# Two transformer layers: cross, gated and linear attention, quantised linear, mixture

A Trainium2 kernel in raw Bass, and a series of changes to it. Each change is traced through the code, then its result is given.

The kernel keeps the rows in `X`, a transposed copy in `XT`, and runs each layer stage as a function over raw engine queues that are ordered by counting semaphores. In `l1_cross_attention`, `step` runs `NI` = 16 times, 14 of them in `nc.Fori`, and handles one batch's context. Its `use` passes each PSUM product through a ring of four banks: PE fills and adds to `ring`, ACT writes a rounded high half and adds to `ring_a`, DVE writes the remainder and adds to `ring_v`, with `USES` = 20 counts per step. `logits` forms scores from `QB` and `KTb` on banks 4 and 5, DVE and ACT turn them into probabilities, and `attend` multiplies these with `Vb` into banks 6 and 7. Pool refills `QB` for the next step in `q_blocks`, which counts its copies on `qblk`, once `score` shows that the step's scores are formed.

## The inputs

The reference program's inputs, by name, type and shape:

~~~text
x: float32 [16, 64, 512]
ctx_1024: float32 [16, 512, 512]
mask_1xSxS2_ff0: float32 [1, 64, 512]
mask_1x1xSxS2_fk1: float32 [1, 1, 64, 512]
L0_xattn_kernel_q: float32 [512, 512]
L0_xattn_bias_q: float32 [512]
L0_xattn_kernel_k: float32 [512, 512]
L0_xattn_bias_k: float32 [512]
L0_xattn_kernel_v: float32 [512, 512]
L0_xattn_bias_v: float32 [512]
L0_attn_conv_w: float32 [512, 4]
L0_attn_Wq: float32 [512, 256]
L0_attn_Wkg: float32 [512, 256]
L0_attn_Wv: float32 [512, 512]
L0_attn_Wg: float32 [512, 512]
L0_attn_bg: float32 [512]
L0_attn_Wout: float32 [512, 512]
L0_attn_aug_balance: float32 [256]
L0_ffn_weight: float32 [512, 512]
L0_ffn_bias: float32 [512]
L1_xattn_Wq: float32 [512, 512]
L1_xattn_bq: float32 [512]
L1_xattn_Wk: float32 [512, 512]
L1_xattn_bk: float32 [512]
L1_xattn_Wv: float32 [512, 512]
L1_xattn_bv: float32 [512]
L1_xattn_Wo: float32 [512, 512]
L1_xattn_bo: float32 [512]
L1_attn_Wq: float32 [512, 512]
L1_attn_bq: float32 [512]
L1_attn_Wk: float32 [512, 512]
L1_attn_bk: float32 [512]
L1_attn_Wv: float32 [512, 512]
L1_attn_bv: float32 [512]
L1_ffn_wi: float32 [2048, 512]
L1_ffn_bi: float32 [2048]
L1_ffn_wo: float32 [512, 2048]
L1_ffn_bo: float32 [512]
L1_ffn_lora_A: float32 [8, 16, 512]
L1_ffn_lora_B: float32 [8, 2048, 16]
L1_ffn_gate_w: float32 [8, 512]
L1_ffn_gate_b: float32 [8]
~~~

## The kernel

This version passes the check below. Parts that the changes do not touch are left out, as marked.

~~~python
from contextlib import ExitStack
import concourse.bass as bass
from concourse import mybir
F32 = mybir.dt.float32
F32R = mybir.dt.float32r
I32 = mybir.dt.int32
ALU = mybir.AluOpType
ACT = mybir.ActivationFunctionType
AX = mybir.AxisListType
P = 128
NI, NP, D = 16, 64, 512
NK = 512
C = D // P
KT = NK // P
ROWS = NI * NP
G = ROWS // P
PG = NP // G
N2 = ROWS // 512
EPS = 1e-5
GH, GDK, GDV = 16, 16, 32
GATE_NORM = 16.0
DECAY_CLAMP = 43.0
XH, XD = 16, 32
XPAIRS = XH // 2
FF, E, R = 2048, 8, 16
FT = FF // P
def after(engine, *ticks):
    for sem, value in ticks:
        engine.wait_ge(sem, value)
class Count:
    def __init__(self, sem, amount=1):
        self.sem, self.amount, self.n = sem, amount, 0
    def mark(self, ins):
        ins.then_inc(self.sem, self.amount)
        self.n += 1
        return (self.sem, self.n * self.amount)
    def now(self):
        return (self.sem, self.n * self.amount)
class Steps:
    def __init__(self, sem, per, first=0):
        self.sem, self.per, self.first = sem, per, first
    def mark(self, ins):
        ins.then_inc(self.sem, 1)
    def at(self, i, j=None):
        return (self.sem, i * self.per + self.first + (self.per if j is None else j))
def build(nc, a, out):
    ctx = ExitStack()
    names = [0]
    def sem(name):
        return ctx.enter_context(nc.semaphore(name))
    def sb(stack, name, shape, dt=F32):
        return stack.enter_context(nc.sbuf_tensor(name, shape, dt))
    pe, dve, act, pool, sp = nc.tensor, nc.vector, nc.scalar, nc.gpsimd, nc.sync
    with ctx:
        bank = ctx.enter_context(nc.psum_tensor("bank", [P, 8, 512], F32))
        X = sb(ctx, "X", [P, G, D])
        XT = sb(ctx, "XT", [P, C, ROWS])
        W = sb(ctx, "W", [P, 7, C, D])
# ... lines 59 to 62 left out
        def open_spare(tag):
            spare["stack"] = ExitStack()
            spare["W"] = sb(spare["stack"], f"W_{tag}", [P, 2, C, D])
        def slot(n):
            return W[:, n, :, :] if n < 7 else spare["W"][:, n - 7, :, :]
        open_spare("early")
        tpe, tdve, tact, tpool = (Count(sem(n)) for n in ("pe_done", "dve_done", "act_done", "pool_done"))
        def load(dst, src, name, engine=None):
            s = Count(sem(f"ld_{name}"), 16)
            return s.mark((engine or sp).dma_start(dst, src))
        def chain(count, engine, ins):
            t = count.mark(ins)
            after(engine, t)
            return t
        def v(ins):
            return chain(tdve, dve, ins)
# ... lines 79 to 82 left out
        def wload(n, name, dram=None, chunks=C, cols=D, lo=0):
            src = a[name] if dram is None else dram
            return load(slot(n)[:, 0:chunks, lo:lo + cols], src.rearrange("(c p) n -> p c n", p=P), f"{name}")
# ... lines 86 to 95 left out
        def pcol(name, c):
            return vecT[:, col[name] + c:col[name] + c + 1]
# ... lines 98 to 107 left out
        vec_ok = tact.mark(act.copy(vecT[:, 0:nvec], bank[:, 7, 0:nvec]))
        def transpose_weight(src, dst, free_bank, scale=1.0):
            done = None
            for c in range(C):
# ... lines 112 to 122 left out
        def batch_of(T, i, n=1):
            return T.rearrange("f c (g i p) -> f c g i p", g=G, i=NI)[:, :, :, i, :]
        def layer_norm_T(stack, tag, order, x_ready, xn, quantise=None):
# ... lines 126 to 168 left out
            return turned[-1], turned[-2], normed[-1]
        def project_T(w, src, m_tiles, evacuate, ready, banks=(0, 1, 2, 3)):
            after(pe, *ready)
            taken = []
            u = 0
            for m in range(m_tiles):
                for n in range(N2):
                    b = banks[u % len(banks)]
                    if u >= len(banks):
                        after(pe, taken[u - len(banks)])
                    for c in range(C):
                        ins = pe.matmul(bank[:, b, :], w[:, c, m * P:(m + 1) * P], src[:, c, n * 512:(n + 1) * 512],
                                        start=(c == 0), stop=(c == C - 1))
                    t = tpe.mark(ins)
                    taken.append(evacuate(m, n, bank[:, b, :], t, u))
                    u += 1
            return taken
        def add_rows(w, src, ready, bias_ok, banks=(0, 1, 2, 3)):
            after(pe, *ready)
            taken = []
# ... lines 189 to 199 left out
        def bias_rows(stack, name, ready):
            row = sb(stack, f"row_{name}", [P, D])
            t = load(row[:], a[name].rearrange("(o n) -> o n", o=1).to_broadcast([P, D]), f"row_{name}")
            after(pool, t, *ready)
            for g in range(G):
                last = tpool.mark(pool.tensor_tensor(X[:, g, :], X[:, g, :], row[:], ALU.add))
            return last
        def l0_cross_attention():
            ph = ExitStack()
            with ph:
# ... lines 210 to 218 left out
                def load_pair(j, u, step):
                    sp.dma_start(raw[:, u, :, :, :].rearrange("p b k f -> p (b k) f"),
                                 a["ctx_1024"].rearrange("(j b) (k p) f -> j p (b k) f", b=2, p=P)[j]
                                 ).then_inc(raw_s[u], 16)
# ... lines 223 to 234 left out
                    def take_q(m, n, psum, t, u):
                        dst = qT[:, m, n * 512:(n + 1) * 512]
                        after(dve, t)
                        return tdve.mark(dve.tensor_scalar(dst, psum, pcol("L0_xattn_bias_q", m), None, ALU.add))
                    q_ok = project_T(W[:, 0, :, :], XT, C, take_q, (w_q0, *xt_ok))
                    def take_q2(m, n, psum, t, u):
                        after(act, t)
                        return tact.mark(act.mul(q2T[:, m, n * 512:(n + 1) * 512], psum, -scale))
# ... lines 243 to 290 left out
                def stage_q(j, u):
                    ring_q = pool.tensor_copy(qs[:, u, :, :], q2T[:, :, bass.ds(j * P, P)])
                    staged.mark(ring_q)
                def pair(j, u, step, more, load_more):
                    after(pe, ring_v.at(j), ring_a.at(j), staged.at(j))
                    for b in range(2):
# ... lines 297 to 350 left out
        def l0_gated_attention():
            ph = ExitStack()
            with ph:
# ... lines 354 to 359 left out
                V = sb(ph, "V", [P, G, D])
# ... lines 361 to 398 left out
                def take_qk(m, n, psum, t, u):
                    eng, cnt, cp = (dve, tdve, dve.tensor_copy) if u % 2 else (act, tact, act.copy)
                    after(eng, t)
                    return cnt.mark(cp(XT[:, m, n * 512:(n + 1) * 512], psum))
# ... lines 403 to 510 left out
                def stage_group(g):
                    g0 = bass.ds(g, 1)
                    if not (isinstance(g, int) and g == 0):
                        after(pool, amm.at(g - 1))
                    stage.mark(pool.tensor_copy(Ks[:].unsqueeze(2), Kd[:, :, g0, :]))
                    stage.mark(pool.tensor_copy(qks[:].unsqueeze(2), qk[:, :, g0, :]))
                    for q4 in range(4):
                        stage.mark(pool.tensor_tensor(
                            Qm[:, 4 * q4:4 * q4 + 4, :],
                            Qd[:, q4 // 2, g0, :].broadcast_to([P, 4, P]),
                            hmask[:, 4 * (q4 % 2):4 * (q4 % 2) + 4].unsqueeze(2).broadcast_to([P, 4, P]), ALU.mult))
                def mix(g):
                    g0 = bass.ds(g, 1)
                    after(pe, stage.at(g))
                    if not (isinstance(g, int) and g == 0):
# ... lines 526 to 528 left out
                    amm.mark(ins)
                    for q4 in range(4):
                        amm.mark(pe.matmul(bank[:, q4, :], Ks[:, q4 // 2, :],
                                           Qm[:, 4 * q4:4 * q4 + 4, :].rearrange("f h r -> f (h r)"), start=True, stop=True))
                    after(dve, amm.at(g, 1))
                    asb.mark(dve.tensor_copy(wrow[:], bank[:, 5, 0:GH]))
                    for q4 in range(4):
                        after(dve, amm.at(g, 2 + q4))
                        asb.mark(dve.tensor_tensor(Am[:, 4 * q4:4 * q4 + 4, :],
                                                   bank[:, q4, :].rearrange("s (h r) -> s h r", h=4),
                                                   cmask[:].unsqueeze(1).broadcast_to([P, 4, P]), ALU.mult))
                    after(dve, asb.at(g, 1))
# ... lines 541 to 543 left out
                def attend(g):
                    after(pe, asb.at(g))
                    for h in range(GH):
                        q4, own = h // 4, h % 4
                        ins = pe.matmul(bank[:, q4, own * P:(own + 1) * P], Am[:, h, :],
                                        V[:, bass.ds(g, 1), q4 * P:(q4 + 1) * P].rearrange("p o d -> p (o d)"),
                                        start=True, stop=True)
                    omm.mark(ins)
                    after(dve, omm.at(g), sig.at(g))
                    def d_(j, ins):
                        chn.mark(ins)
                        after(dve, chn.at(g, j))
                    for own in range(4):
                        cut = lambda ap: ap.rearrange("p (q h d) -> p q h d", q=4, h=4)[:, :, own, :]
                        col0 = own * P + own * GDV
                        d_(1 + own, dve.tensor_tensor(cut(o[:]), bank[:, 0:4, col0:col0 + GDV], cut(wv[:]), ALU.add))
                    d_(5, dve.tensor_reduce(mom[:, 0, :], heads(o[:]), AX.X, ALU.add))
                    d_(6, dve.tensor_scalar(mom[:, 0, :], mom[:, 0, :], 1.0 / GDV, None, ALU.mult))
                    d_(7, dve.tensor_tensor(heads(o[:]), heads(o[:]), over(mom[:, 0, :]), ALU.subtract))
                    after(act, chn.at(g, 7))
                    sqr.mark(act.activation(sq[:], o[:], ACT.Square))
# ... lines 565 to 568 left out
                    rst.mark(pool.tensor_tensor(mom[:, 1, :], mom[:, 1, :], half[:], ALU.pow))
                    ynm.mark(dve.tensor_tensor(o[:], o[:], sg[:, bass.ds(g, 1), :].rearrange("p o d -> p (o d)"), ALU.mult))
                    after(dve, ynm.at(g, 1), rst.at(g))
                    ynm.mark(dve.tensor_tensor(heads(o[:]), heads(o[:]), over(mom[:, 1, :]), ALU.mult))
                def project(g):
# ... lines 574 to 577 left out
                    after(act, ytm.at(g))
                    ytc.mark(act.copy(yT[:], bank[:, 6, :].rearrange("f (c r) -> f c r", c=C)))
                    after(pe, ytc.at(g))
                    for c in range(C):
                        ins = pe.matmul(bank[:, 7, :], yT[:, c, :], slot(7)[:, c, :], start=(c == 0), stop=(c == C - 1))
                    prj.mark(ins)
                    after(dve, prj.at(g))
                    xg = X[:, bass.ds(g, 1), :].rearrange("p o d -> p (o d)")
                    xad.mark(dve.tensor_tensor(xg, xg, bank[:, 7, :], ALU.add))
                def group(g, more):
                    mix(g)
                    if more:
                        stage_group(g + 1)
                    if not (isinstance(g, int) and g == 0):
                        project(g - 1)
                    attend(g)
# ... lines 594 to 601 left out
        MAGIC = 1.5 * 2.0 ** 23 / 8
        def quantise(src, scratch, amax, inv, ready):
            n = src.shape[1]
            blocks = src.rearrange("p g (b k) -> p (g b) k", k=32)
            nb = n * (D // 32)
            wide = lambda ap: ap.unsqueeze(2).broadcast_to([P, nb, 32])
            eb = scratch.rearrange("p (b k) -> p b k", k=32)
            flat_s = src.rearrange("p g d -> p (g d)")
            after(dve, *ready)
            v(dve.tensor_reduce(amax, blocks, AX.X, ALU.max, apply_absolute_value=True))
# ... lines 612 to 616 left out
            v(dve.scalar_tensor_tensor(out=flat_s, in0=flat_s, scalar=-2.0 ** -21, in1=scratch, op0=ALU.add, op1=ALU.add))
            v(dve.tensor_tensor(flat_s, flat_s, scratch, ALU.subtract))
            return v(dve.tensor_tensor(blocks, blocks, wide(amax), ALU.mult))
        def l0_quantised_linear():
            ph = ExitStack()
            with ph:
# ... lines 623 to 628 left out
                for s, name in enumerate(("L1_xattn_Wq", "L1_xattn_Wk", "L1_xattn_Wv", "L1_xattn_Wo")):
                    w_x[name] = wload(s, name)
                wq_ok = quantise(slot(8), scratch[:], amax[:], inv[:], (w_raw,))
                after(pe, wq_ok)
                wd_ok, _ = transpose_weight(slot(8), wdT, 4)
                def q_rows(x, normed):
                    first = quantise(x[:, 0:4, :], scratch[:], amax[:], inv[:], (normed[3],))
                    second = quantise(x[:, 4:8, :], scratch[:], amax[:], inv[:], (normed[7],))
                    return [first] * 4 + [second] * 4
                xt_ok = layer_norm_T(ph, "n3", "tile", tdve.now(), xn, q_rows)
                b_ok = bias_rows(ph, "L0_ffn_bias", (xt_ok[2],))
                return add_rows(wdT, XT, (*xt_ok, wd_ok), b_ok)
        w_x = {}
        def l1_cross_attention():
            ph = ExitStack()
            with ph:
                raw = slot(4)
                PR = W[:, 5:7, :, :].rearrange("p s c n -> p (s c) n")
                qT = W[:, 1:3, :, :].rearrange("p s c n -> p (s c n)").rearrange("p (c n) -> p c n", c=C)
                Wkv = sb(ph, "Wkv", [P, 2, 2, C, D], F32R)
                ctxT = sb(ph, "ctxT4", [P, 2, C, NK], F32R)
                KTb = sb(ph, "KTb", [P, 2, C, NK], F32R)
                Vb = sb(ph, "Vb", [P, 2, KT, D], F32R)
                QB = sb(ph, "QB", [P, 2, XPAIRS, P], F32R)
                PT = sb(ph, "PT", [P, 2, 2, KT, 2, P], F32R)
                q_low = [slot(0).rearrange("p c n -> p (c n)").rearrange("p (c n) -> p c n", c=2),
                         sb(ph, "q_low", [P, 2, ROWS])]
                mask = sb(ph, "mask4", [P, NK])
                low = sb(ph, "low4", [P, XPAIRS])
                total = sb(ph, "total4", [P, XPAIRS])
                carrier = sb(ph, "carrier", [P, 4])
                scale = float(XD) ** -0.5
                raw_s = sem("raw4_in")
                def load_context(i):
                    sp.dma_start(raw[:], a["ctx_1024"].rearrange("i (k p) f -> i p k f", p=P)[i]).then_inc(raw_s, 16)
                load_context(0)
                zero_ok = tpool.mark(pool.memset(carrier[:], 0.0))
                after(act, zero_ok)
                m_in = [load(mask[h * NP:(h + 1) * NP, :], a["mask_1x1xSxS2_fk1"][0, 0], f"mask4_{h}", act) for h in range(2)]
                after(dve, *m_in)
                mask_ok = v(dve.tensor_scalar(mask[:], mask[:], 1e9, None, ALU.mult))
                qb_zero = tpool.mark(pool.memset(QB[:].bitcast(F32), 0.0))
                for n, name in enumerate(("L1_xattn_Wk", "L1_xattn_Wv")):
                    after(act, w_x[name])
                    t = tact.mark(act.copy(Wkv[:, 0, n, :, :], W[:, 1 + n, :, :]))
                    after(dve, t)
                    w_split = tdve.mark(dve.tensor_tensor(Wkv[:, 1, n, :, :], W[:, 1 + n, :, :],
                                                          Wkv[:, 0, n, :, :].bitcast(F32), ALU.subtract))
                xn = PR.rearrange("p j n -> p (j n)").rearrange("p (g d) -> p g d", g=G)
                xt_ok = layer_norm_T(ph, "n4", "batch", tdve.now(), xn)
                b_ok = bias_rows(ph, "L1_xattn_bo", (xt_ok[2],))
                def take_q(m, n, psum, t, u):
                    after(dve, t, w_split)
                    return tdve.mark(dve.tensor_scalar(qT[:, m, n * 512:(n + 1) * 512], psum,
                                                       pcol("L1_xattn_bq", m), -scale, ALU.add, ALU.mult))
                q_ok = project_T(W[:, 0, :, :], XT, C, take_q, (w_x["L1_xattn_Wq"], *xt_ok))
                for c in range(C):
                    q_c, low_c = qT[:, c, :], q_low[c // 2][:, c % 2, :]
                    after(act, q_ok[-1])
                    after(dve, tact.mark(act.copy(low_c.bitcast(F32R), q_c)))
                    t = v(dve.tensor_tensor(low_c, q_c, low_c, ALU.subtract))
                    after(pool, t)
                    q_split = tpool.mark(pool.tensor_tensor(q_c, q_c, low_c, ALU.subtract))
                oT = XT
                after(pe, w_split, q_ok[-1])
                AHEAD, USES = 12, 20
                ring = sem("c_ring")
                ring_a = sem("c_ring_a")
                ring_v = sem("c_ring_v")
                def use(i, k, fill, high, low_half, view=lambda x: x, bias=None, free=True):
                    b = bank[:, k % 4, :]
                    n = i * USES + (k + 1)
                    if free:
                        after(pe, (ring_v, i * USES + (k - 3)))
                    fill(b).then_inc(ring, 1)
                    after(act, (ring, n))
                    (act.copy(high, view(b)) if bias is None else
                     act.activation(high, b, ACT.Identity, bias=bias)).then_inc(ring_a, 1)
                    after(dve, (ring_a, n))
                    rounded = high.bitcast(F32)
                    (dve.tensor_tensor(low_half, view(b), rounded, ALU.subtract) if bias is None else
                     dve.scalar_tensor_tensor(out=low_half, in0=b, scalar=bias, in1=rounded, op0=ALU.add,
                                              op1=ALU.subtract)).then_inc(ring_v, 1)
                def out_of_ring(i, k):
                    return (ring_v, i * USES + (k + 1))
                def product(dst, stationary, moving, steps):
                    passes = [(s_, x, y) for s_ in range(steps) for x, y in ((0, 0), (0, 1), (1, 0))]
                    for n, (s_, x, y) in enumerate(passes):
                        ins = pe.matmul(dst, stationary(x, s_), moving(y, s_), start=(n == 0), stop=(n == len(passes) - 1))
                    return ins
                def context_T(i, k0, c, first=False):
                    def fill(b):
                        for k in range(KT):
                            ins = pe.transpose(b[:, k * P:(k + 1) * P], raw[:, k, c * P:(c + 1) * P], ident[:])
                        return ins
                    use(i, k0 + c, fill, ctxT[:, 0, c, :], ctxT[:, 1, c, :], free=not first)
                def keys_T(i, k0, m):
                    if m == 0:
                        after(pe, out_of_ring(i, k0 - 1))
                    use(i, k0 + m, lambda b: product(b, lambda h, c: Wkv[:, h, 0, c, m * P:(m + 1) * P],
                                                     lambda h, c: ctxT[:, h, c, :], C),
                        KTb[:, 0, m, :], KTb[:, 1, m, :], bias=pcol("L1_xattn_bk", m))
                def value_rows(i, k0, k):
                    use(i, k0 + k, lambda b: product(b, lambda h, c: ctxT[:, h, c, k * P:(k + 1) * P],
                                                     lambda h, c: Wkv[:, h, 1, c, :], C),
                        Vb[:, 0, k, :], Vb[:, 1, k, :])
                score = Steps(sem("c_score"), XPAIRS)
                lowest = Steps(sem("c_low"), XPAIRS)
                expd = Steps(sem("c_exp"), XPAIRS)
                recip = Steps(sem("c_recip"), XPAIRS)
                normed = Steps(sem("c_norm"), XPAIRS)
                qblk = Steps(sem("c_qblk"), 12)
                av = Steps(sem("c_av"), 1)
                avc_v = Steps(sem("c_avc_v"), 2)
                avc_a = Steps(sem("c_avc_a"), 2)
                def q_blocks(i):
                    n = 0
                    for q4 in range(4):
                        r = slice(32 * q4, 32 * q4 + 32)
                        block = lambda h: QB[r, h, q4 // 2::2, NP * (q4 % 2):NP * (q4 % 2) + NP]
                        for dst, src in ((block(0), qT[r, :, bass.ds(i * NP, NP)]),
                                         (block(1)[:, 0:2, :], q_low[0][r, :, bass.ds(i * NP, NP)]),
                                         (block(1)[:, 2:4, :], q_low[1][r, :, bass.ds(i * NP, NP)])):
                            if n:
                                after(pool, qblk.at(i, n))
                            qblk.mark(pool.tensor_copy(dst, src))
                            n += 1
                def softmax_tail(i, j):
                    after(dve, expd.at(i, j + 1))
                    recip.mark(dve.reciprocal(total[:, j:j + 1], total[:, j:j + 1]))
                    after(dve, recip.at(i, j + 1))
                    normed.mark(dve.tensor_scalar(PR[:, j, :], PR[:, j, :], total[:, j:j + 1], None, ALU.mult))
                def logits(i, j):
                    if j >= 2:
                        after(pe, lowest.at(i, j - 1))
                    score.mark(product(bank[:, 4 + j % 2, :], lambda h, _: QB[:, h, j, :],
                                       lambda h, _: KTb[:, h, j // 2, :], 1))
                    after(dve, score.at(i, j + 1))
                    if j >= 2:
                        softmax_tail(i, j - 2)
                    else:
                        dve.memset(carrier[:, j:j + 1], 0.0)
                    lowest.mark(dve.tensor_tensor_reduce(out=PR[:, j, :], in0=bank[:, 4 + j % 2, :], in1=mask[:], scale=1.0,
                                                         scalar=3.0e38, op0=ALU.add, op1=ALU.min,
                                                         accum_out=low[:, j:j + 1]))
                    after(act, lowest.at(i, j + 1))
                    expd.mark(act.activation(PR[:, j, :], PR[:, j, :], ACT.Exp, bias=low[:, j:j + 1], scale=-1.0,
                                             accum_out=total[:, j:j + 1]))
                def probabilities_T(i, k0, j):
                    after(pe, normed.at(i, j + 1))
                    def fill(b):
                        for k in range(KT):
                            ins = pe.transpose(b[:, k * P:(k + 1) * P], PR[:, j, k * P:(k + 1) * P], ident[:])
                        return ins
                    m = j // 2
                    use(i, k0 + j, fill, PT[:, m % 2, 0, :, j % 2, :], PT[:, m % 2, 1, :, j % 2, :],
                        view=lambda b: b.rearrange("p (k r) -> p k r", k=KT))
                def attend(i, k0, m):
                    after(pe, out_of_ring(i, k0 + 2 * m + 1))
                    return product(bank[:, 6 + m // 2, (m % 2) * 256:(m % 2) * 256 + 256],
                                   lambda h, k: Vb[:, h, k, m * P:(m + 1) * P],
                                   lambda h, k: PT[:, m % 2, h, k, :, :].rearrange("p j r -> p (j r)"), KT)
                def step(i, more, load_more):
                    act.activation(carrier[:, 3:4], carrier[:, 2:3], ACT.Exp)
                    after(pe, qblk.at(i), out_of_ring(i, 7))
                    for k in range(KT):
                        logits(i, k)
                        value_rows(i, KT + C, k)
                    k0 = AHEAD
                    if more:
                        after(pe, (raw_s, (i + 2) * 16))
                        for c in range(C):
                            context_T(i, k0, c)
                        if load_more:
                            after(sp, (ring, i * USES + (k0 + C)))
                            load_context(i + 2)
                    logits(i, 4)
                    logits(i, 5)
                    if more:
                        keys_T(i, k0 + C, 0)
                    logits(i, 6)
                    logits(i, 7)
                    if more:
                        after(pool, score.at(i))
                        q_blocks(i + 1)
                        keys_T(i, k0 + C, 1)
                    softmax_tail(i, XPAIRS - 2)
                    softmax_tail(i, XPAIRS - 1)
                    if more:
                        keys_T(i, k0 + C, 2)
                        keys_T(i, k0 + C, 3)
                        k0 += 8
                    for m in range(C + 1):
                        if m < C:
                            probabilities_T(i, k0, 2 * m)
                            probabilities_T(i, k0, 2 * m + 1)
                        if m == 1:
                            after(pe, out_of_ring(i, AHEAD - 1))
                        if m >= 1:
                            ins = attend(i, k0, m - 1)
                    av.mark(ins)
                    for q4 in range(4):
                        r = slice(32 * q4, 32 * q4 + 32)
                        src = bank[r, 6:8, :].rearrange("f b (m n) -> f (b m) n", m=2)[:, :, NP * q4:NP * q4 + NP]
                        src = src.rearrange("f m (g p) -> f m g p", g=G)
                        dst = batch_of(oT[r, :, :], i)
                        if q4 % 2:
                            after(act, av.at(i))
                            avc_a.mark(act.copy(dst, src))
                        else:
                            after(dve, av.at(i))
                            avc_v.mark(dve.tensor_copy(dst, src))
                after(pool, qb_zero, b_ok, q_split)
                q_blocks(0)
                after(pe, (raw_s, 16))
                for c in range(C):
                    context_T(0, 0, c, first=True)
                after(sp, (ring, C))
                load_context(1)
                for m in range(C):
                    keys_T(0, C, m)
                with nc.Fori(0, NI - 2) as i:
                    step(i, True, True)
                step(NI - 2, True, False)
                step(NI - 1, False, False)
                after(dve, avc_v.at(NI - 1), avc_a.at(NI - 1))
                for c in range(C):
                    bv_ok = tdve.mark(dve.tensor_scalar(oT[:, c, :], oT[:, c, :], pcol("L1_xattn_bv", c), None, ALU.add))
                return add_rows(W[:, 3, :, :], oT, (bv_ok, w_x["L1_xattn_Wo"]), b_ok)
        def l1_linear_attention():
            ph = ExitStack()
            with ph:
                w_in = [wload(4 + n, f"L1_attn_W{'qkv'[n]}") for n in range(3)]
                bq = sb(ph, "bq5", [P, D])
                bq_in = load(bq[:], a["L1_attn_bq"].rearrange("(o n) -> o n", o=1).to_broadcast([P, D]), "bq5", act)
                wT = sb(ph, "wT5", [P, 3, C, D])
                kT = sb(ph, "kT5", [P, C, ROWS])
                vT = sb(ph, "vT5", [P, C, ROWS])
                V = sb(ph, "V5", [P, NI // 2, D])
                q = sb(ph, "q5", [P, D])
                qT = sb(ph, "qT5", [P, C, P])
                at = sb(ph, "at5", [P, P])
                block = sb(ph, "block5", [P, P])
                low = sb(ph, "low5", [P, 2])
                ext = sb(ph, "ext5", [P, 2, NI])
                scale = float(D) ** -0.5
                chain(tpool, pool, pool.memset(block[:], 0.0))
                for h in range(2):
                    blk_ok = chain(tpool, pool, pool.memset(block[h * NP:(h + 1) * NP, h * NP:(h + 1) * NP], 1.0))
                after(pe, *w_in)
                wt_ok = None
                for n in range(3):
                    wt_ok, _ = transpose_weight(W[:, 4 + n, :, :], wT[:, n, :, :], 4, scale=-1.0 if n == 0 else 1.0)
                    after(pe, wt_ok)
                load_mixture_out(wt_ok)
# ... lines 884 to 887 left out
                def softmax_positions(T, m, bias_name, factor):
                    def take(_, n, psum, t, u):
                        after(act, t)
                        return tact.mark(act.activation(T[:, m, n * 512:(n + 1) * 512], psum, ACT.Identity,
                                                        bias=pcol(bias_name, m)))
                    return take
                def softmax_over_positions(T, m, ready, factor, slot):
                    seg = T[:, m, :].rearrange("f (i p) -> f i p", i=NI)
                    wide = ext[:, slot, :].unsqueeze(2).broadcast_to([P, NI, NP])
                    after(dve, *ready)
                    v(dve.tensor_reduce(ext[:, slot, :], seg, AX.X, ALU.max))
                    t = v(dve.tensor_tensor(seg, seg, wide, ALU.subtract))
                    after(act, t)
                    t = tact.mark(act.activation(T[:, m, :], T[:, m, :], ACT.Exp))
                    after(dve, t)
                    v(dve.tensor_reduce(ext[:, slot, :], seg, AX.X, ALU.add))
                    v(dve.reciprocal(ext[:, slot, :], ext[:, slot, :]))
                    if factor != 1.0:
                        v(dve.tensor_scalar(ext[:, slot, :], ext[:, slot, :], factor, None, ALU.mult))
                    return v(dve.tensor_tensor(seg, seg, wide, ALU.mult))
                after(pe, *xt_ok, wt_ok)
# ... lines 909 to 911 left out
                for T, n_w, name, factor in ((vT, 2, "L1_attn_bv", 1.0), (kT, 1, "L1_attn_bk", scale)):
                    for m in range(C):
                        halves = []
                        for n in range(N2):
# ... lines 916 to 921 left out
                            after(act, tpe.mark(ins))
                            taken.append(tact.mark(act.activation(T[:, m, n * 512:(n + 1) * 512], bank[:, b, :],
                                                                  ACT.Identity, bias=pcol(name, m))))
                            halves.append(taken[-1])
# ... lines 926 to 929 left out
                for j in range(NI // 2):
# ... lines 931 to 935 left out
                    after(act, tpe.mark(ins))
                    rows.append(tact.mark(act.copy(V[:, j, :], bank[:, b, :])))
                oT = vT
                after(pe, soft[-1], taken[-1], *rows[-2:])
                after(dve, blk_ok)
                prev = None
                for j in range(NI // 2):
# ... lines 943 to 949 left out
                    if prev is not None:
                        after(dve, prev["qT"])
                    q_free = v(dve.tensor_tensor_reduce(out=q[:], in0=bank[:, 0, :], in1=bq[:], scale=1.0, scalar=3.0e38,
                                                        op0=ALU.add, op1=ALU.min, accum_out=low[:, 0:1]))
                    after(act, q_free)
                    t = tact.mark(act.activation(q[:], q[:], ACT.Exp, bias=low[:, 0:1], scale=-1.0, accum_out=low[:, 1:2]))
                    after(dve, t)
                    v(dve.reciprocal(low[:, 1:2], low[:, 1:2]))
# ... lines 958 to 962 left out
                    after(act, qt_pe)
                    t = tact.mark(act.copy(qT[:], bank[:, 1, :].rearrange("f (c r) -> f c r", c=C)))
                    after(pe, t)
                    for c in range(C):
                        ins = pe.matmul(bank[:, 2, 0:P], kT[:, c, cols], qT[:, c, :], start=(c == 0), stop=(c == C - 1))
                    t = tpe.mark(ins)
                    after(dve, t)
                    t = v(dve.tensor_tensor(at[:], bank[:, 2, 0:P], block[:], ALU.mult))
                    after(pe, t)
                    for c in range(C):
# ... lines 973 to 975 left out
                    for b in range(2):
                        src = bank[:, 3, :].rearrange("f (c b g p) -> f c b g p", c=C, b=2, g=G)[:, :, b, :, :]
                        o_ok = v(dve.tensor_copy(batch_of(oT[:], 2 * j + b), src))
                    prev = {"q": q_free, "qT": qt_pe}
                after(pe, o_ok)
                added = []
# ... lines 982 to 991 left out
        def load_mixture_out(ready):
            after(sp, ready)
            src = a["L1_ffn_wo"].rearrange("(c p) f -> c p f", p=P)
            for c in range(C):
                w_m.append(load(slot(4 + c).rearrange("p c n -> p (c n)"), src[c], f"ffn_wo_{c}"))
        def l1_mixture():
            ph = ExitStack()
            with ph:
                wi = W[:, 0:4, :, :].rearrange("p s c n -> p (s c) n")
                wi_in = load(wi, a["L1_ffn_wi"].rearrange("(t p) k -> p t k", p=P), "ffn_wi")
                wo = [slot(4 + c).rearrange("p c n -> p (c n)") for c in range(C)]
                small = slot(8)[:, 0:2, :]
                lb = sb(ph, "lb6", [P, FT, E, R])
# ... lines 1005 to 1016 left out
                BT = sb(ph, "BT", [P, FF])
                AT = sb(ph, "AT", [P, C, P])
# ... lines 1019 to 1023 left out
                S = sb(ph, "S6", [P, G, E])
                T = sb(ph, "T6", [P, G, E])
# ... lines 1026 to 1094 left out
                evac = []
                def turn(parts, dst):
                    nonlocal u
                    b = u % 4
                    if u >= 4:
                        after(pe, evac[u - 4])
                    for k, part in enumerate(parts):
                        ins = pe.transpose(bank[:, b, k * P:(k + 1) * P], part, ident[:])
                    after(act, tpe.mark(ins))
                    evac.append(tact.mark(act.copy(dst, bank[:, b, :])))
                    u += 1
# ... lines 1106 to 1131 left out
                def hidden(n, f, u):
                    b = u % 4
                    cols = slice(n * 512, (n + 1) * 512)
                    if u >= 4:
                        after(pe, relu2[u - 4])
                    for c in range(C):
                        pe.matmul(bank[:, b, :], wiT[:, c, f * P:(f + 1) * P], XT[:, c, cols], start=(c == 0), stop=False)
                    t = tpe.mark(pe.matmul(bank[:, b, :], BT[:, f * P:(f + 1) * P], z1[:, cols], start=False, stop=True))
                    after(act, t)
                    if u >= 2:
                        after(act, joined[u - 2])
                    relu1.append(tact.mark(act.activation(h1[:, u % 2, :], bank[:, b, :], ACT.Relu, bias=pcol("L1_ffn_bi", f))))
                def second(n, f, u):
                    b = u % 4
                    cols = slice(n * 512, (n + 1) * 512)
                    after(pe, relu1[u])
                    t = tpe.mark(pe.matmul(bank[:, b, :], BT[:, f * P:(f + 1) * P], z2[:, cols], start=False, stop=True,
                                           skip_group_check=True))
                    after(dve, t)
                    if u >= 2:
                        after(dve, produced[u - 2])
                    relu2.append(v(dve.tensor_scalar(h2[:, u % 2, :], bank[:, b, :], pcol("L1_ffn_bi", f), 0.0, ALU.add, ALU.max)))
                    joined.append(tdve.mark(dve.tensor_tensor(h2[:, u % 2, :], h2[:, u % 2, :], h1[:, u % 2, :], ALU.add)))
# ... lines 1155 to 1179 left out
        def store(x_ok):
            after(sp, x_ok, *w_m)
            s_out = Count(sem("st_out"), 16)
            for i in range(NI):
                t = s_out.mark(sp.dma_start(out[i].rearrange("(g p) f -> p g f", p=PG), X[i * PG:(i + 1) * PG, :, :]))
            after(sp, t)
# ... lines 1186 to 1196 left out
LAST = 6
_INS = ['x', 'ctx_1024', 'mask_1xSxS2_ff0', 'mask_1x1xSxS2_fk1',
# ... lines 1199 to 1205 left out
def kernel(**inputs):
# ... lines 1207 to 1212 left out
    for name in _INS:
        arr = _np.ascontiguousarray(inputs[name])
        arrays[f"in_{name}_dram"] = arr
        aps[name] = nc.dram_tensor(f"in_{name}_dram", arr.shape, _mybir.dt.from_np(arr.dtype),
                                   kind="ExternalInput").ap()
    out = nc.dram_tensor("out_0_dram", (NI, NP, D), F32, kind="ExternalOutput").ap()
# ... lines 1219 to 1222 left out
~~~

## The check

Each version is built for the chip and then run in the instruction-level simulator with its race detector on. The run must end, and the outputs must be finite and agree with the reference within bounds. A version can fail by a data race (a PSUM bank conflict among them), a semaphore race, a deadlock, NaN or inf, wrong values, a read of memory that it has not written, or a refusal by the build. The simulator fills memory that was never written with NaN and refuses most reads of bytes that still belong to an earlier tile.

## Change 1, to the kernel above

~~~diff
--- before.py
+++ after.py
@@ -789,16 +789,16 @@
                                    lambda h, k: Vb[:, h, k, m * P:(m + 1) * P],
                                    lambda h, k: PT[:, m % 2, h, k, :, :].rearrange("p j r -> p (j r)"), KT)
                 def step(i, more, load_more):
-                    act.activation(carrier[:, 3:4], carrier[:, 2:3], ACT.Exp)
                     after(pe, qblk.at(i), out_of_ring(i, 7))
-                    for k in range(KT):
-                        logits(i, k)
-                        value_rows(i, KT + C, k)
                     k0 = AHEAD
                     if more:
                         after(pe, (raw_s, (i + 2) * 16))
-                        for c in range(C):
-                            context_T(i, k0, c)
+                        context_T(i, k0, 0)
+                        context_T(i, k0, 1)
+                        logits(i, 0)
+                        context_T(i, k0, 2)
+                        logits(i, 1)
+                        context_T(i, k0, 3)
                         if load_more:
                             after(sp, (ring, i * USES + (k0 + C)))
                             load_context(i + 2)
~~~

The change rewrites the start of `step`: it drops the dummy Exp, the four `value_rows` calls and the loop over `logits`, and interleaves `logits(i, 0)` and `logits(i, 1)` with the `context_T` calls. Two things are to be checked: whether every `ring_v` count waited for in `use` is still reached with `USES` at 20, and whether each step still issues all `XPAIRS` calls of `logits`.

`use` lets PE fill for use `k` once `ring_v` reaches `i * USES + (k - 3)`, and each use adds one to `ring`, `ring_a` and `ring_v`. Before the loop `context_T` takes uses 0 to 3 and `keys_T` uses 4 to 7, so `ring_v` stops at 8. Uses 8 to 11 belonged to `value_rows`, and `AHEAD` = 12 and `USES` = 20 still count them. The first fill of step 0 is now `context_T(i, k0, 0)`, use 12, for which PE waits until `ring_v` is 9.

The ninth count can come only from DVE's instruction for use 12, which waits for `ring_a` at 13. ACT's copy before it waits for `ring` at 13. `ring` stands at 8, and its next increment is the fill that PE holds back. PE waits for DVE, DVE for ACT, and ACT for PE.

The remaining `logits` calls are 0, 1, 4, 5, 6 and 7, six of the eight that `score.at(i)` counts, and four when `more` is false. That is a second fault, but PE meets `context_T` before any `logits`, so the ring stops it first.

Verdict: it deadlocks.

Result: the version deadlocked.

~~~text
DeadlockException: Deadlock detected!
simulate(): machine quiescent with 15 timeline(s) still parked — deadlock:
  Core 0: PE waits for DVE, DVE waits for ACT, ACT waits for PE.
  The program has branches, so an instruction said to be still to come may never run.
  Core 0: PE is stuck at I-2625 (Matmult, kernel.py:722): c_ring_v (Sem163) is 8 and must be >= 9. DVE I-2640 (TensorTensor, kernel.py:709) would add 1, but DVE is stuck at it; 39 more instructions would add to it.
  Core 0: DVE is stuck at I-2640 (TensorTensor, kernel.py:709): c_ring_a (Sem162) is 8 and must be >= 13. ACT I-2634 (TensorCopy, kernel.py:705) would add 1, but ACT is stuck at it; 39 more instructions would add to it.
  Core 0: ACT is stuck at I-2634 (TensorCopy, kernel.py:705): c_ring (Sem161) is 8 and must be >= 13. PE I-2628 (Matmult, kernel.py:7
~~~

## Change 2, to the kernel above

~~~diff
--- before.py
+++ after.py
@@ -790,10 +790,11 @@
                                    lambda h, k: PT[:, m % 2, h, k, :, :].rearrange("p j r -> p (j r)"), KT)
                 def step(i, more, load_more):
                     act.activation(carrier[:, 3:4], carrier[:, 2:3], ACT.Exp)
-                    after(pe, qblk.at(i), out_of_ring(i, 7))
                     for k in range(KT):
+                        value_rows(i, KT + C, k)
+                        if k == 0:
+                            after(pe, qblk.at(i), out_of_ring(i, 7))
                         logits(i, k)
-                        value_rows(i, KT + C, k)
                     k0 = AHEAD
                     if more:
                         after(pe, (raw_s, (i + 2) * 16))
~~~

The change issues `value_rows` before `logits` in each pass of the first loop of `step`, and moves the wait on `qblk` and `out_of_ring(i, 7)` behind the first `value_rows`. Two things are to be checked: whether the `ring_v` wait inside `use` alone covers the first `value_rows`' reads of `ctxT`, and whether `Vb` is overwritten only after the previous step's `attend` has read it.

`value_rows(i, KT + C, 0)` is use 8, so `use` holds PE until `ring_v` is `i * USES + 5`. DVE adds each `ring_v` count after waiting for the same count of `ring_a`, so one count covers ACT's high half and DVE's low half. In step 0, `ctxT` comes from uses 0 to 3, counts 1 to 4. In later steps it comes from uses 12 to 15 of the step before, whose last count is `(i - 1) * 20 + 16`, or `i * 20 - 4`. Both lie under the wait. On PE, `QB` and `KTb` are read only by `logits`, which stays behind the moved wait.

`Vb` is written in `use` by ACT, after `ring` reaches `i * USES + 9`, and then by DVE, after `ring_a` does. That `ring` count rides on the last matmul of the value product, which PE issues behind every `attend` of step `i - 1`. The Trainium skill's page "TensorE: Matmul & The Clock Gate" states that matmuls start and complete in program order. The old `Vb` has therefore been read before either half is overwritten.

Verdict: it passes the check.

Result: the version passed the check.

## Change 3, to the kernel above

~~~diff
--- before.py
+++ after.py
@@ -746,13 +746,12 @@
                     for q4 in range(4):
                         r = slice(32 * q4, 32 * q4 + 32)
                         block = lambda h: QB[r, h, q4 // 2::2, NP * (q4 % 2):NP * (q4 % 2) + NP]
-                        for dst, src in ((block(0), qT[r, :, bass.ds(i * NP, NP)]),
-                                         (block(1)[:, 0:2, :], q_low[0][r, :, bass.ds(i * NP, NP)]),
-                                         (block(1)[:, 2:4, :], q_low[1][r, :, bass.ds(i * NP, NP)])):
-                            if n:
-                                after(pool, qblk.at(i, n))
-                            qblk.mark(pool.tensor_copy(dst, src))
-                            n += 1
+                        q_i = qT[r, :, bass.ds(i * NP, NP)]
+                        if q4:
+                            after(pool, qblk.at(i, 2 * q4))
+                        qblk.mark(pool.tensor_copy(block(0), q_i))
+                        after(pool, qblk.at(i, 2 * q4 + 1))
+                        qblk.mark(pool.tensor_tensor(block(1), q_i, block(0).bitcast(F32), ALU.subtract))
                 def softmax_tail(i, j):
                     after(dve, expd.at(i, j + 1))
                     recip.mark(dve.reciprocal(total[:, j:j + 1], total[:, j:j + 1]))
~~~

The change makes `q_blocks` compute the low half of `QB` by subtracting `block(0)` from `qT`, in place of copying it from `q_low`, with two marks per `q4`. Two things are to be checked: whether `qT` still holds the unsplit queries when `q_blocks` reads it, and whether the marks on `qblk` per step add up to the count that `Steps` was given.

The splitting loop before the steps still runs. It writes a rounded copy of the query into `low_c`, turns that into the remainder, and then `q_c` becomes `q_c` minus `low_c`. After `q_split`, `qT` holds only the rounded part. `block(1)`, formed as `q_i` minus `block(0)`, is then the difference between a rounded value and its own copy, so the low half of the query is lost.

`q_blocks(0)` already writes such a low half, but no score is formed from it, because of the counts. `q_blocks` now marks `qblk` twice for each of four `q4`, eight marks, while the kernel still has `qblk = Steps(sem("c_qblk"), 12)`. The waits inside `q_blocks(0)` ask for at most 7 and pass, and Pool leaves `qblk` at 8. In step 0, `after(pe, qblk.at(i), out_of_ring(i, 7))` asks for 12.

More marks can come only from `q_blocks(i + 1)`, and Pool stands before it at `after(pool, score.at(i))`, needing eight scores. `score` is 0, since every `logits` lies behind PE's wait. PE waits for Pool and Pool for PE.

Verdict: it deadlocks.

Result: the version deadlocked.

~~~text
DeadlockException: Deadlock detected!
simulate(): machine quiescent with 10 timeline(s) still parked — deadlock:
  Core 0: PE waits for PL, PL waits for PE.
  The program has branches, so an instruction said to be still to come may never run.
  Core 0: PE is stuck at I-6307 (FusedRegOps, just before kernel.py:717): c_qblk (Sem169) is 8 and must be >= 12. PL I-2950 (TensorCopy, kernel.py:752) would add 1, but comes 1 instruction after I-6317, where PL is stuck; 15 more instructions would add to it.
  Core 0: PL is stuck at I-6317 (FusedRegOps, just before kernel.py:752): c_score (Sem164) is 0 and must be >= 8. PE I-2612 (Matmult, kernel.py:717) would add 1, but comes 3 instructions after I-6307, where PE is stuck; 23 more instructions would add to it.
[cut]
~~~

## Change 4, on top of change 2

~~~diff
--- before.py
+++ after.py
@@ -789,7 +789,7 @@
                                    lambda h, k: Vb[:, h, k, m * P:(m + 1) * P],
                                    lambda h, k: PT[:, m % 2, h, k, :, :].rearrange("p j r -> p (j r)"), KT)
                 def step(i, more, load_more):
-                    act.activation(carrier[:, 3:4], carrier[:, 2:3], ACT.Exp)
+                    act.activation(carrier[:, 2:3], carrier[:, 2:3], ACT.Exp)
                     for k in range(KT):
                         value_rows(i, KT + C, k)
                         if k == 0:
~~~

The change makes the dummy Exp at the head of `step` write `carrier[:, 2:3]`, the column it reads, instead of `carrier[:, 3:4]`. Two things are to be checked: whether the values that build up in `carrier[:, 2:3]` over the `NI` steps stay harmless to the check, and whether each step's read of that column is ordered after the previous step's write.

Pool zeroes `carrier[:]` once, and ACT waits on `zero_ok` before it goes on. `step` runs `NI` = 16 times, 14 in `nc.Fori` and two after it. Each run's first ACT instruction now replaces column 2 by its own exponential. The column goes 0, then 1, 2.72, 15.2 and about 3.8e6 after four steps. The fifth step takes the exponential of 3.8e6, far past the fp32 range, and writes inf to all 128 partitions. In the version it starts from, column 2 stayed 0 and column 3 received 1 every time.

Between two of these Exps in a loop trip, ACT executes 20 ring uses and eight row Exps, each behind a wait on PE or DVE. The Trainium skill's page "VectorE: DVE Perf Modes" reports stale same-engine reads for consecutive instructions with no semaphore between them, which is not the case here. Each step therefore reads the previous step's value, and the growth is as computed.

Nothing else in `l1_cross_attention` reads column 2, so a chip's output would be unharmed, but the check refuses this activation when it produces inf.

Verdict: it produces NaN or inf.

Result: the version produced NaN or inf.

~~~text
NonfiniteError: dt.float32@carrier_set+2:[[4, 128], [1, 1]]_acted has 128 nonfinite elements, 100%
~~~

## Change 5, on top of change 2

~~~diff
--- before.py
+++ after.py
@@ -651,12 +651,10 @@
                 Vb = sb(ph, "Vb", [P, 2, KT, D], F32R)
                 QB = sb(ph, "QB", [P, 2, XPAIRS, P], F32R)
                 PT = sb(ph, "PT", [P, 2, 2, KT, 2, P], F32R)
-                q_low = [slot(0).rearrange("p c n -> p (c n)").rearrange("p (c n) -> p c n", c=2),
-                         sb(ph, "q_low", [P, 2, ROWS])]
                 mask = sb(ph, "mask4", [P, NK])
                 low = sb(ph, "low4", [P, XPAIRS])
                 total = sb(ph, "total4", [P, XPAIRS])
-                carrier = sb(ph, "carrier", [P, 4])
+                carrier = sb(ph, "carrier", [P, 3])
                 scale = float(XD) ** -0.5
                 raw_s = sem("raw4_in")
                 def load_context(i):
@@ -682,13 +680,6 @@
                     return tdve.mark(dve.tensor_scalar(qT[:, m, n * 512:(n + 1) * 512], psum,
                                                        pcol("L1_xattn_bq", m), -scale, ALU.add, ALU.mult))
                 q_ok = project_T(W[:, 0, :, :], XT, C, take_q, (w_x["L1_xattn_Wq"], *xt_ok))
-                for c in range(C):
-                    q_c, low_c = qT[:, c, :], q_low[c // 2][:, c % 2, :]
-                    after(act, q_ok[-1])
-                    after(dve, tact.mark(act.copy(low_c.bitcast(F32R), q_c)))
-                    t = v(dve.tensor_tensor(low_c, q_c, low_c, ALU.subtract))
-                    after(pool, t)
-                    q_split = tpool.mark(pool.tensor_tensor(q_c, q_c, low_c, ALU.subtract))
                 oT = XT
                 after(pe, w_split, q_ok[-1])
                 AHEAD, USES = 12, 20
@@ -737,22 +728,20 @@
                 expd = Steps(sem("c_exp"), XPAIRS)
                 recip = Steps(sem("c_recip"), XPAIRS)
                 normed = Steps(sem("c_norm"), XPAIRS)
-                qblk = Steps(sem("c_qblk"), 12)
+                qblk = Steps(sem("c_qblk"), 8)
                 av = Steps(sem("c_av"), 1)
                 avc_v = Steps(sem("c_avc_v"), 2)
                 avc_a = Steps(sem("c_avc_a"), 2)
                 def q_blocks(i):
-                    n = 0
                     for q4 in range(4):
                         r = slice(32 * q4, 32 * q4 + 32)
                         block = lambda h: QB[r, h, q4 // 2::2, NP * (q4 % 2):NP * (q4 % 2) + NP]
-                        for dst, src in ((block(0), qT[r, :, bass.ds(i * NP, NP)]),
-                                         (block(1)[:, 0:2, :], q_low[0][r, :, bass.ds(i * NP, NP)]),
-                                         (block(1)[:, 2:4, :], q_low[1][r, :, bass.ds(i * NP, NP)])):
-                            if n:
-                                after(pool, qblk.at(i, n))
-                            qblk.mark(pool.tensor_copy(dst, src))
-                            n += 1
+                        q_i = qT[r, :, bass.ds(i * NP, NP)]
+                        if q4:
+                            after(pool, qblk.at(i, 2 * q4))
+                        qblk.mark(pool.tensor_copy(block(0), q_i))
+                        after(pool, qblk.at(i, 2 * q4 + 1))
+                        qblk.mark(pool.tensor_tensor(block(1), q_i, block(0).bitcast(F32), ALU.subtract))
                 def softmax_tail(i, j):
                     after(dve, expd.at(i, j + 1))
                     recip.mark(dve.reciprocal(total[:, j:j + 1], total[:, j:j + 1]))
@@ -789,7 +778,7 @@
                                    lambda h, k: Vb[:, h, k, m * P:(m + 1) * P],
                                    lambda h, k: PT[:, m % 2, h, k, :, :].rearrange("p j r -> p (j r)"), KT)
                 def step(i, more, load_more):
-                    act.activation(carrier[:, 3:4], carrier[:, 2:3], ACT.Exp)
+                    act.activation(carrier[:, 2:3], carrier[:, 2:3], ACT.Exp)
                     for k in range(KT):
                         value_rows(i, KT + C, k)
                         if k == 0:
@@ -839,7 +828,7 @@
                         else:
                             after(dve, av.at(i))
                             avc_v.mark(dve.tensor_copy(dst, src))
-                after(pool, qb_zero, b_ok, q_split)
+                after(pool, qb_zero, b_ok, q_ok[-1])
                 q_blocks(0)
                 after(pe, (raw_s, 16))
                 for c in range(C):
~~~

The change removes `q_low` and its splitting loop, computes the low half of `QB` inside `q_blocks`, sets `qblk` to eight, and shrinks `carrier` to three columns with the dummy Exp in place. Two things are to be checked: whether `carrier[:, 2:3]` may be fed back through Exp in every step, and whether `block(0)` holds rounded values when `block(1)` is formed from `qT`.

`carrier` now has columns 0 to 2. `logits` clears columns 0 and 1 with `dve.memset(carrier[:, j:j + 1], 0.0)`, and column 2 is zeroed once, by Pool before the steps. At the head of each of the 16 steps ACT runs `act.activation(carrier[:, 2:3], carrier[:, 2:3], ACT.Exp)`, so the column is fed back: 0, 1, 2.72, 15.2, about 3.8e6. The next exponential, in the step with `i` = 4, exceeds fp32 and leaves inf in every partition.

`block(0)` is written by `pool.tensor_copy` into `QB`, which is `F32R`, so it holds rounded values. The subtraction follows `after(pool, qblk.at(i, 2 * q4 + 1))`, which that copy's mark satisfies, and `qT` is no longer split beforehand. Two marks for each of four `q4` match the eight given to `Steps`. This place holds.

The fed-back column decides. No other line of `l1_cross_attention` reads column 2, so a chip's results would not be harmed. The check counts an inf that this activation writes, and the fifth step writes one.

Verdict: it produces NaN or inf.

Result: the version produced NaN or inf.

~~~text
NonfiniteError: dt.float32@carrier_set+2:[[3, 128], [1, 1]]_acted has 128 nonfinite elements, 100%
~~~

## Change 6, on top of change 2

~~~diff
--- before.py
+++ after.py
@@ -651,8 +651,6 @@
                 Vb = sb(ph, "Vb", [P, 2, KT, D], F32R)
                 QB = sb(ph, "QB", [P, 2, XPAIRS, P], F32R)
                 PT = sb(ph, "PT", [P, 2, 2, KT, 2, P], F32R)
-                q_low = [slot(0).rearrange("p c n -> p (c n)").rearrange("p (c n) -> p c n", c=2),
-                         sb(ph, "q_low", [P, 2, ROWS])]
                 mask = sb(ph, "mask4", [P, NK])
                 low = sb(ph, "low4", [P, XPAIRS])
                 total = sb(ph, "total4", [P, XPAIRS])
@@ -682,13 +680,6 @@
                     return tdve.mark(dve.tensor_scalar(qT[:, m, n * 512:(n + 1) * 512], psum,
                                                        pcol("L1_xattn_bq", m), -scale, ALU.add, ALU.mult))
                 q_ok = project_T(W[:, 0, :, :], XT, C, take_q, (w_x["L1_xattn_Wq"], *xt_ok))
-                for c in range(C):
-                    q_c, low_c = qT[:, c, :], q_low[c // 2][:, c % 2, :]
-                    after(act, q_ok[-1])
-                    after(dve, tact.mark(act.copy(low_c.bitcast(F32R), q_c)))
-                    t = v(dve.tensor_tensor(low_c, q_c, low_c, ALU.subtract))
-                    after(pool, t)
-                    q_split = tpool.mark(pool.tensor_tensor(q_c, q_c, low_c, ALU.subtract))
                 oT = XT
                 after(pe, w_split, q_ok[-1])
                 AHEAD, USES = 12, 20
@@ -737,22 +728,20 @@
                 expd = Steps(sem("c_exp"), XPAIRS)
                 recip = Steps(sem("c_recip"), XPAIRS)
                 normed = Steps(sem("c_norm"), XPAIRS)
-                qblk = Steps(sem("c_qblk"), 12)
+                qblk = Steps(sem("c_qblk"), 8)
                 av = Steps(sem("c_av"), 1)
                 avc_v = Steps(sem("c_avc_v"), 2)
                 avc_a = Steps(sem("c_avc_a"), 2)
                 def q_blocks(i):
-                    n = 0
                     for q4 in range(4):
                         r = slice(32 * q4, 32 * q4 + 32)
                         block = lambda h: QB[r, h, q4 // 2::2, NP * (q4 % 2):NP * (q4 % 2) + NP]
-                        for dst, src in ((block(0), qT[r, :, bass.ds(i * NP, NP)]),
-                                         (block(1)[:, 0:2, :], q_low[0][r, :, bass.ds(i * NP, NP)]),
-                                         (block(1)[:, 2:4, :], q_low[1][r, :, bass.ds(i * NP, NP)])):
-                            if n:
-                                after(pool, qblk.at(i, n))
-                            qblk.mark(pool.tensor_copy(dst, src))
-                            n += 1
+                        q_i = qT[r, :, bass.ds(i * NP, NP)]
+                        if q4:
+                            after(pool, qblk.at(i, 2 * q4))
+                        qblk.mark(pool.tensor_copy(block(0), q_i))
+                        after(pool, qblk.at(i, 2 * q4 + 1))
+                        qblk.mark(pool.tensor_tensor(block(1), q_i, block(0).bitcast(F32), ALU.subtract))
                 def softmax_tail(i, j):
                     after(dve, expd.at(i, j + 1))
                     recip.mark(dve.reciprocal(total[:, j:j + 1], total[:, j:j + 1]))
@@ -839,7 +828,7 @@
                         else:
                             after(dve, av.at(i))
                             avc_v.mark(dve.tensor_copy(dst, src))
-                after(pool, qb_zero, b_ok, q_split)
+                after(pool, qb_zero, b_ok, q_ok[-1])
                 q_blocks(0)
                 after(pe, (raw_s, 16))
                 for c in range(C):
~~~

The change removes `q_low` and its splitting loop, forms the low half of `QB` in `q_blocks` as `qT` minus `block(0)`, and sets `qblk` to eight marks per step. Two things are to be checked: whether `q_ok[-1]` covers every write of `qT` that `q_blocks(0)` reads, and whether the two halves in `QB` sum to the full query after rounding.

`project_T` calls `take_q` for `C` = 4 values of `m` and `N2` = 2 values of `n`, eight times, and each call writes one 512-column piece of `qT` with a mark on `tdve`. All eight marks come from DVE and add to one semaphore. `q_ok[-1]` is the eighth mark's total, a count that also needs the seven before it. `after(pool, qb_zero, b_ok, q_ok[-1])` stands in front of `q_blocks(0)`, so all of `qT`, as well as the zeroing of `QB`, is complete before Pool reads.

With the splitting loop gone, `qT` keeps the unsplit query. `block(0)` is its copy into `F32R`, rounded. Pool then waits for `qblk.at(i, 2 * q4 + 1)`, which that copy's mark supplies, and writes query minus rounded part into `block(1)`. Both sides have shape 32 by 4 by 64. The halves sum to the query except for the remainder's own rounding to `F32R`, which the copy from `q_low` made too. Four `q4` with two marks give eight, so `qblk.at(i)` = `8 * i + 8` is reached every step.

Verdict: it passes the check.

Result: the version passed the check.

## Change 7, on top of change 6

~~~diff
--- before.py
+++ after.py
@@ -654,14 +654,12 @@
                 mask = sb(ph, "mask4", [P, NK])
                 low = sb(ph, "low4", [P, XPAIRS])
                 total = sb(ph, "total4", [P, XPAIRS])
-                carrier = sb(ph, "carrier", [P, 4])
+                carrier = sb(ph, "carrier", [P, 2])
                 scale = float(XD) ** -0.5
                 raw_s = sem("raw4_in")
                 def load_context(i):
                     sp.dma_start(raw[:], a["ctx_1024"].rearrange("i (k p) f -> i p k f", p=P)[i]).then_inc(raw_s, 16)
                 load_context(0)
-                zero_ok = tpool.mark(pool.memset(carrier[:], 0.0))
-                after(act, zero_ok)
                 m_in = [load(mask[h * NP:(h + 1) * NP, :], a["mask_1x1xSxS2_fk1"][0, 0], f"mask4_{h}", act) for h in range(2)]
                 after(dve, *m_in)
                 mask_ok = v(dve.tensor_scalar(mask[:], mask[:], 1e9, None, ALU.mult))
@@ -719,20 +717,22 @@
                     use(i, k0 + m, lambda b: product(b, lambda h, c: Wkv[:, h, 0, c, m * P:(m + 1) * P],
                                                      lambda h, c: ctxT[:, h, c, :], C),
                         KTb[:, 0, m, :], KTb[:, 1, m, :], bias=pcol("L1_xattn_bk", m))
-                def value_rows(i, k0, k):
-                    use(i, k0 + k, lambda b: product(b, lambda h, c: ctxT[:, h, c, k * P:(k + 1) * P],
-                                                     lambda h, c: Wkv[:, h, 1, c, :], C),
-                        Vb[:, 0, k, :], Vb[:, 1, k, :])
+                def values(i, k0):
+                    for k in range(KT):
+                        use(i, k0 + k, lambda b, k=k: product(b, lambda h, c: ctxT[:, h, c, k * P:(k + 1) * P],
+                                                              lambda h, c: Wkv[:, h, 1, c, :], C),
+                            Vb[:, 0, k, :], Vb[:, 1, k, :])
                 score = Steps(sem("c_score"), XPAIRS)
                 lowest = Steps(sem("c_low"), XPAIRS)
                 expd = Steps(sem("c_exp"), XPAIRS)
                 recip = Steps(sem("c_recip"), XPAIRS)
                 normed = Steps(sem("c_norm"), XPAIRS)
-                qblk = Steps(sem("c_qblk"), 8)
+                qblk = Steps(sem("c_qblk"), 12)
                 av = Steps(sem("c_av"), 1)
                 avc_v = Steps(sem("c_avc_v"), 2)
                 avc_a = Steps(sem("c_avc_a"), 2)
                 def q_blocks(i):
+                    n = 0
                     for q4 in range(4):
                         r = slice(32 * q4, 32 * q4 + 32)
                         block = lambda h: QB[r, h, q4 // 2::2, NP * (q4 % 2):NP * (q4 % 2) + NP]
@@ -778,36 +778,35 @@
                                    lambda h, k: Vb[:, h, k, m * P:(m + 1) * P],
                                    lambda h, k: PT[:, m % 2, h, k, :, :].rearrange("p j r -> p (j r)"), KT)
                 def step(i, more, load_more):
-                    act.activation(carrier[:, 3:4], carrier[:, 2:3], ACT.Exp)
-                    for k in range(KT):
-                        value_rows(i, KT + C, k)
-                        if k == 0:
-                            after(pe, qblk.at(i), out_of_ring(i, 7))
-                        logits(i, k)
+                    after(pe, qblk.at(i), out_of_ring(i, 7))
                     k0 = AHEAD
                     if more:
                         after(pe, (raw_s, (i + 2) * 16))
-                        for c in range(C):
-                            context_T(i, k0, c)
+                        context_T(i, k0, 0)
+                        context_T(i, k0, 1)
+                        logits(i, 0)
+                        context_T(i, k0, 2)
+                        logits(i, 1)
+                        context_T(i, k0, 3)
                         if load_more:
                             after(sp, (ring, i * USES + (k0 + C)))
                             load_context(i + 2)
-                    logits(i, 4)
-                    logits(i, 5)
-                    if more:
-                        keys_T(i, k0 + C, 0)
-                    logits(i, 6)
-                    logits(i, 7)
-                    if more:
-                        after(pool, score.at(i))
-                        q_blocks(i + 1)
-                        keys_T(i, k0 + C, 1)
-                    softmax_tail(i, XPAIRS - 2)
-                    softmax_tail(i, XPAIRS - 1)
-                    if more:
-                        keys_T(i, k0 + C, 2)
-                        keys_T(i, k0 + C, 3)
+                        for m in range(C):
+                            if m < C - 1:
+                                logits(i, 2 * m + 2)
+                                logits(i, 2 * m + 3)
+                            else:
+                                softmax_tail(i, XPAIRS - 2)
+                                softmax_tail(i, XPAIRS - 1)
+                                after(pool, score.at(i))
+                                q_blocks(i + 1)
+                            keys_T(i, k0 + C, m)
                         k0 += 8
+                    else:
+                        for j in range(XPAIRS):
+                            logits(i, j)
+                        softmax_tail(i, XPAIRS - 2)
+                        softmax_tail(i, XPAIRS - 1)
                     for m in range(C + 1):
                         if m < C:
                             probabilities_T(i, k0, 2 * m)
@@ -828,6 +827,8 @@
                         else:
                             after(dve, av.at(i))
                             avc_v.mark(dve.tensor_copy(dst, src))
+                    if more:
+                        values(i, k0 + 8)
                 after(pool, qb_zero, b_ok, q_ok[-1])
                 q_blocks(0)
                 after(pe, (raw_s, 16))
@@ -837,6 +838,7 @@
                 load_context(1)
                 for m in range(C):
                     keys_T(0, C, m)
+                values(0, 8)
                 with nc.Fori(0, NI - 2) as i:
                     step(i, True, True)
                 step(NI - 2, True, False)
~~~

The change computes `Vb` one step ahead through `values`, reorders `logits`, `context_T` and `keys_T` in `step`, drops the dummy Exp and two `carrier` columns, and sets `qblk` to twelve. Two things are to be checked: whether the use numbers passed to `values` keep `ring` and `ring_v` consecutive across steps, and whether `q_blocks` makes as many `qblk` marks as `qblk.at(i)` waits for.

The uses before the loop are 0 to 3 for `context_T`, 4 to 7 for `keys_T` and 8 to 11 for `values(0, 8)`. In a step with `more`, `context_T` takes 12 to 15, `keys_T` 16 to 19, `probabilities_T` 20 to 27 and `values(i, k0 + 8)` 28 to 31. With `USES` = 20, uses 28 to 31 are the next step's 8 to 11, so the counts on `ring` and `ring_v` stay consecutive.

`q_blocks` makes two marks for each of four `q4`, eight per call, while `Steps` now receives 12 for `qblk`. `q_blocks(0)` waits for at most 7 inside itself and finishes with `qblk` at 8. Step 0 opens with `after(pe, qblk.at(i), out_of_ring(i, 7))`, and `qblk.at(0)` is 12.

Pool's next marks are in `q_blocks(i + 1)`, behind `after(pool, score.at(i))`, which needs 8. All eight `logits` of the step come after PE's wait, so `score` is 0. PE is four `qblk` counts short, Pool eight `score` counts short, and each waits for the other.

Verdict: it deadlocks.

Result: the version deadlocked.

~~~text
DeadlockException: Deadlock detected!
simulate(): machine quiescent with 7 timeline(s) still parked — deadlock:
  Core 0: PE waits for PL, PL waits for PE.
  The program has branches, so an instruction said to be still to come may never run.
  Core 0: PE is stuck at I-6272 (FusedRegOps, just before kernel.py:711): c_qblk (Sem169) is 8 and must be >= 12. PL I-2951 (TensorCopy, kernel.py:742) would add 1, but comes 1 instruction after I-6282, where PL is stuck; 15 more instructions would add to it.
  Core 0: PL is stuck at I-6282 (FusedRegOps, just before kernel.py:742): c_score (Sem164) is 0 and must be >= 8. PE I-2688 (Matmult, kernel.py:706) would add 1, but comes 14 instructions after I-6272, where PE is stuck; 23 more instructions would add to it.
[cut]
~~~

## Change 8, on top of change 6

~~~diff
--- before.py
+++ after.py
@@ -779,11 +779,10 @@
                                    lambda h, k: PT[:, m % 2, h, k, :, :].rearrange("p j r -> p (j r)"), KT)
                 def step(i, more, load_more):
                     act.activation(carrier[:, 3:4], carrier[:, 2:3], ACT.Exp)
+                    after(pe, qblk.at(i), out_of_ring(i, 7))
                     for k in range(KT):
+                        logits(i, k)
                         value_rows(i, KT + C, k)
-                        if k == 0:
-                            after(pe, qblk.at(i), out_of_ring(i, 7))
-                        logits(i, k)
                     k0 = AHEAD
                     if more:
                         after(pe, (raw_s, (i + 2) * 16))
~~~

The change puts the wait on `qblk` and `out_of_ring(i, 7)` back at the head of `step`'s PE work and issues `logits` before `value_rows` in each pass. Two things are to be checked: whether that wait covers all of `QB` and `KTb` that `logits` reads, and whether every `value_rows` has read `ctxT` before `context_T` refills it.

`logits` reads `QB` and `KTb`. Each `q_blocks` call makes eight marks, so `qblk.at(i)` = `8 * i + 8` needs every copy and subtraction up to step `i`. `KTb` comes from `keys_T`: counts 5 to 8 of `ring_v` in step 0, and `i * 20 - 3` to `i * 20` in later steps. `out_of_ring(i, 7)` waits for `i * 20 + 8`, at or above all of these, and DVE's count follows ACT's through `ring_a`, so both halves are written. The wait precedes `logits(i, 0)` on PE.

The four `value_rows` are uses 8 to 11, with `ring` counts `i * 20 + 9` to `i * 20 + 12`. `ctxT` is refilled by ACT in `context_T`, first after `ring` reaches `i * 20 + 13`, and by DVE after `ring_a`. PE issues that transpose behind the last value matmul, and the Trainium skill's page "TensorE: Matmul & The Clock Gate" states that matmuls complete in program order. All reads of `ctxT` have ended by then. The value fills wait for `ring_v` at `i * 20 + 5` to `i * 20 + 8`, already met, so alternating them with `logits` blocks nothing.

Verdict: it passes the check.

Result: the version passed the check.
